# A change to a kernel

A Trainium2 kernel in raw Bass. Each change is traced through the code before it is run; then its result is given, and at the end why.

## The inputs

The reference program's inputs, by name, type and shape:

~~~text
x: float32 [1250, 768]
src: int32 [41250]
dst: int32 [41250]
L0_gnn_Wsrc: float32 [2, 768, 768]
L0_gnn_bsrc: float32 [2, 768]
L0_gnn_Wdst: float32 [2, 768, 768]
L0_gnn_bdst: float32 [2, 768]
L0_gnn_attn: float32 [2, 8, 96]
L0_gnn_ln_w: float32 [2, 768]
L0_gnn_ln_b: float32 [2, 768]
L0_gnn_on_w: float32 [768]
L0_gnn_on_b: float32 [768]
L0_mix_W_qkv: float32 [768, 2304]
L0_mix_b_qkv: float32 [2304]
L0_mix_W_out: float32 [768, 768]
L0_mix_b_out: float32 [768]
L0_ffn_in_weight: float32 [384, 768]
L0_ffn_in_bias: float32 [384]
L0_ffn_out_weight: float32 [384, 768]
~~~

## The kernel

This version passes the check below. Parts that the changes do not touch are left out, as marked.

~~~python
from contextlib import ExitStack, contextmanager
import concourse.bass as bass
from concourse import mybir
F32, BF16, I32 = mybir.dt.float32, mybir.dt.bfloat16, mybir.dt.int32
ALU, ACT, AX = mybir.AluOpType, mybir.ActivationFunctionType, mybir.AxisListType
P = 128
N, D, E = 1250, 768, 41250
LAYERS, H = 2, 8
HD = D // H
NT = -(-N // P)
FULL = N // P
LAST = N - FULL * P
KC = D // P
HALF = D // 2
HK = P // H
HW = HD + 1
QUAD = 4
# ... lines 18 to 24 left out
UNROLL = 4
S = 32
QS = P // S
# ... lines 28 to 34 left out
SPLIT = 3
SP_ROWS = SPLIT * S
THIRD, THIRD_BITS = 171, 9
BANK = 512
# ... lines 39 to 51 left out
    def __init__(self, engine, sem, at=0):
        self.engine, self.sem, self.at = engine, sem, at
    def __call__(self, instruction):
        self.at = self.at + 1
# ... lines 56 to 58 left out
    def sb(name, shape, dtype=F32):
        return ctx.enter_context(nc.sbuf_tensor(name, shape, dtype))
# ... lines 61 to 75 left out
def rows_of(ap, t):
    return ap[:, bass.ds(t, 1), :].rearrange("p o d -> p (o d)")
# ... lines 78 to 82 left out
    def __init__(self, sb, name, sems, count=NT):
        self.count = count
        self.stats = sb(name + "_stats", [P, 2 * count, 6])
        self.mean = sb(name + "_mean", [P, count])
        self.dev = sb(name + "_dev", [P, count, 4])
        self.var = sb(name + "_var", [P, count])
        self.rstd = sb(name + "_rstd", [P, count])
        self.work = sb(name + "_work", [P, count])
        self.stats_done, self.order, self.applied = sems
# ... lines 92 to 116 left out
        for _ in range(ROOT_STEPS):
# ... lines 118 to 240 left out
        at = j * NM
# ... lines 242 to 253 left out
        ident=sb("ident", [P, P]),
        iota_p=sb("iota_p", [P, 1]),
        node_of=sb("node_of", [P, 1]),
        split_of=sb("split_of", [P, 1]),
# ... lines 258 to 263 left out
        src_index=sb("src_index", [P, NM + UNROLL, G], I32),
# ... lines 265 to 278 left out
        table=dram("table", [NT * P, TX]),
# ... lines 280 to 282 left out
def by_head(ap):
    return ap.rearrange("p (g h r) -> p h g r", h=H, r=QUAD)
# ... lines 285 to 294 left out
def places_of(nc, engine, places, m, macros, count=NS):
# ... lines 296 to 305 left out
    def __init__(self, nc, sb):
        self.room = sb("ah_room", [P, 2 * G * TX])
        self.w_src, self.w_loaded = self.room[:, 0:KC * D].rearrange("p (c n) -> p c n", c=KC), nc.alloc_semaphore("ah_w_loaded")
        self.rows = [self.room[:, b * G * TX:(b + 1) * G * TX].rearrange("p (j x) -> p j x", j=G) for b in range(2)]
        self.place = [sb(f"ah_place{b}", [SP_ROWS, ME], BF16) for b in range(2)]
        self.index = [sb(f"ah_index{b}", [P, G], I32) for b in range(UNROLL)]
        self.attn_rows, self.attn_size, self.attn_sign = sb("ah_attn_rows", [KC, P]), sb("ah_attn_size", [P, KC]), sb("ah_attn_sign", [P, KC])
        self.cont_b, self.ends = sb("ah_cont_b", [P, 1], BF16), sb("ah_ends", [P, 2])
        self.pair_sign, self.sign_mask = sb("ah_pair_sign", [P, KC]), sb("ah_sign_mask", [P, KC, H])
# ... lines 315 to 317 left out
        def sb(name, shape, dtype=F32):
            return ctx.enter_context(nc.sbuf_tensor(f"{name}_{layer}", shape, dtype))
# ... lines 320 to 322 left out
        index, attn_size, pair_sign, sign_mask = ahead.index, ahead.attn_size, ahead.pair_sign, ahead.sign_mask
        place = [*ahead.place, *(sb(f"at_place{b}", [SP_ROWS, ME], BF16) for b in range(2, UNROLL))]
        relu = [sb(f"at_relu{c}", [P, ME]) for c in range(KC)]
        flags = [sb(f"at_flags{b}", [P, 2, P], BF16) for b in range(UNROLL)]
        left = [sb(f"at_left{b}", [P, P]) for b in range(2)]
        right, shifted = sb("at_right", [P, P]), sb("at_shifted", [P, P])
# ... lines 329 to 334 left out
        reached, known, apart = sb("at_reached", [P, 1]), sb("at_known", [P, 1]), sb("at_apart", [P, 1])
# ... lines 336 to 338 left out
        turned = [psum(f"at_turned{c}") for c in range(BANKS)]
# ... lines 340 to 344 left out
        local_loaded, flags_loaded, gathered = (
            sems[len(AT_SIGNALS) + k * UNROLL:len(AT_SIGNALS) + (k + 1) * UNROLL] for k in range(3))
# ... lines 347 to 581 left out
                def copy_index(m, b):
                    dve.tensor_copy(index[b][:], rows_of(src_index, m)).then_inc(index_ready, 1)
# ... lines 584 to 659 left out
CUTS = [(at, min(CUT, NT * P - at)) for at in range(0, NT * P, CUT)]
assert CUT <= BANK
class TileLists:
    def __init__(self, keep, sb):
        self.start, self.first = sb("mx_start", [P, NS + 1]), sb("ix_first", [P, NS + 1])
        self.size, self.size_i, self.none = sb("ix_size", [P, NS]), sb("ix_size_i", [P, NS], I32), sb("ix_none", [P, NS])
        self.tile_no, self.step_to = sb("ix_tile_no", [P, COLS]), sb("ix_step", [P, NS - 1])
        self.passed, self.share = sb("ix_passed", [P, COLS, NS - 1]), sb("ix_share", [P, COLS, NS - 1])
        self.split_i, self.quarter = sb("ix_split_i", [P, 1], I32), sb("ix_quarter", [P, COLS], I32)
        self.blk, self.blk_i, self.shift = sb("ix_blk", [P, COLS]), sb("ix_blk_i", [P, COLS], I32), sb("ix_shift", [P, COLS])
        self.base, self.base_i = sb("ix_base", [P, COLS]), sb("ix_base_i", [P, COLS], I32)
        self.base_made, self.lists_made = keep(["ix_base_made", "ix_lists_made"])
# ... lines 672 to 683 left out
        start, first, size, size_i, none, tile_no, step_to = self.start, self.first, self.size, self.size_i, self.none, self.tile_no, self.step_to
# ... lines 685 to 711 left out
def load_and_mix(keep, lists, first_ps, turn_bias, query_products, query_exp, take_query, bias_turned, x, src, dst, W_qkv, b_qkv, nodes_t, kv, wq, q_bias, wq_loaded, q_bias_loaded, nc, nodes, ident, iota_p, node_of, split_of, iota_row,
                 row_valid, head_mask, head_rows, quarter_mask, src_pad, dst_pad, unsorted, **_):
    with ExitStack() as ctx:
        sb = allocator(nc, ctx)
# ... lines 716 to 722 left out
        here, after, falls = sb("mx_here", [EP, ER]), sb("mx_after", [EP, ER]), sb("mx_falls", [EP, ER])
# ... lines 724 to 726 left out
        turned = first_ps[:].rearrange("p b n -> p (b n)")
        key_ps = ctx.enter_context(nc.psum_tensor("mx_key_ps", [P, 2, BANK], F32))
        value_ps = ctx.enter_context(nc.psum_tensor("mx_value_ps", [P, 2, BANK], F32))
        kv_ps = ctx.enter_context(nc.psum_tensor("mx_kv_ps", [P, 2, BANK], F32))
# ... lines 731 to 738 left out
        w_loaded = [keep([f"mx_w_loaded{s}{half}" for half in range(2)]) for s in range(2)]
# ... lines 740 to 827 left out
                def product(t, s, ps, taken, done):
                    if t:
                        pe.wait_ge(taken, t)
                    for half in range(2):
                        if t == 0:
                            pe.wait_ge(w_loaded[s][half], 16)
                        for c in range(KC):
                            last = pe.matmul(ps[:, half, 0:HALF], nodes_t[:, c, t * P:(t + 1) * P], w[s][:, c, half * HALF:(half + 1) * HALF],
                                             start=c == 0, stop=c == KC - 1)
                    last.then_inc(done, 1)
# ... lines 838 to 966 left out
ROWS = 4
def mix_queries_out_and_index(keep, lists, first_ps, room, query, query_products, query_exp, take_query, q_done, q_ready, ahead, Wsrc, W_qkv, kv, wq, wq_loaded, out_loads, x, dst, w_out, out_bias, offset, out_loaded, mixed_t, x_mix, late_mixed, nc, ident, iota_p, node_of, split_of, iota_row, src_index,
                      dst_local, first_dst, still_first, block_of, sum_of, src_pad, dst_pad, local_rows, global_rows, run_flags, block_list, **_):
    with ExitStack() as ctx:
        sb = allocator(nc, ctx)
# ... lines 972 to 974 left out
        before = sb("ix_before", [1, 1])
# ... lines 976 to 985 left out
        row, same, near, diff = (sb("ix_" + s, [1, NM, G]) for s in ("row", "same", "near", "diff"))
        spare = sb("ix_spare", [1, G])
        runs = sb("ix_runs", [P, COLS, 2, P], BF16)
        banks = ctx.enter_context(nc.psum_tensor("mx_banks", [P, 6, BANK], F32))
        num_ps, den_ps = ([banks[:, 2 * k + b, :] for b in range(2)] for k in range(2))
        out_ps, ps = [banks[:, 4:6, :], first_ps[:]], banks[:, 0:3, :]
        zeroed, pair_ready, weighed, out_taken, q_order = keep(["mx2_" + s for s in (
            "zeroed", "pair_ready", "weighed", "out_taken", "order")])
        CH = len(CUTS)
        STEPS = PAIRS * CH
# ... lines 996 to 1000 left out
        gathered = nc.alloc_semaphore("ix_gathered")
# ... lines 1002 to 1221 left out
def turned_nodes(sums):
    return sums[:].rearrange("p s d -> p (s d)")[:, 0:NT * D].rearrange("p (c n) -> p c n", c=KC)
def mix(keep, ahead, sums, Wsrc, x, src, dst, W_qkv, b_qkv, W_out, b_out, on_b, k):
    nc = k["nc"]
    with ExitStack() as ctx:
        sb = allocator(nc, ctx)
# ... lines 1228 to 1230 left out
        first_ps = ctx.enter_context(nc.psum_tensor("mx_first_ps", [P, 2, BANK], F32))
# ... lines 1232 to 1236 left out
        def query_products(pe, k):
# ... lines 1238 to 1240 left out
            for c in range(KC):
                last = pe.matmul(first_ps[:, k % 2, 0:size], wq[f % 2][:, c, :], nodes_t[:, c, at:at + size], start=c == 0, stop=c == KC - 1)
# ... lines 1243 to 1247 left out
        def query_exp(act, k):
            f, size = k // len(CUTS), CUTS[k % len(CUTS)][1]
# ... lines 1250 to 1255 left out
        def take_query(dve, k):
            f, size = k // len(CUTS), CUTS[k % len(CUTS)][1]
# ... lines 1258 to 1264 left out
        w_out, out_bias, offset = sb("mx_wo", [P, KC, D]), sb("mx_bo", [P, D]), sb("mx_offset", [P, D])
# ... lines 1266 to 1271 left out
class RowNorms:
    def __init__(self, nc, sb, name, parts, kinds):
        self.exponent, self.order, self.rooted = sb(name + "_exponent", [P, kinds * max(n for _, n in parts)]), nc.alloc_semaphore(name + "_order"), nc.alloc_semaphore(name + "_rooted")
        self.parts, self.kinds, self.width = parts, kinds, max(n for _, n in parts)
        self.total, self.centre = (sb(f"{name}_{s}", [P, kinds * NT]) for s in ("total", "centre"))
        shape = [P, len(parts) + kinds - 1, kinds * self.width]
        self.spread, self.rstd = sb(name + "_spread", shape), sb(name + "_rstd", shape)
        self.var = sb(name + "_var", shape[0:1] + shape[2:])
    def column(self, ap, t, kind):
        return ap[:, kind * NT + t:kind * NT + t + 1]
    def place(self, ap, t, kind):
        for g, (first, n) in enumerate(self.parts):
# ... lines 1284 to 1287 left out
        return next(g for g, (first, n) in enumerate(self.parts) if first <= t < first + n)
# ... lines 1289 to 1296 left out
    def ready(self, engine, t, kind=0):
        engine.wait_ge(self.rooted, self.part_of(t) * self.kinds + kind + 1)
    def scales(self, step, part, kind=0):
# ... lines 1300 to 1305 left out
class Settle:
    def __init__(self, nc, sb, psum, name, layer, sums, nodes, ident, ln_w, ln_b, norms, spare_ps=None, spared=0):
        self.spare_ps, self.spared = spare_ps, spared
        self.norms, self.parts = norms, norms.parts
        self.layer, self.sums, self.nodes, self.ident, self.ln_w, self.ln_b = layer, sums, nodes, ident, ln_w, ln_b
        self.gain, self.offset = sb(name + "_gain", [P, D]), sb(name + "_offset", [P, D])
        self.mean = [sb(f"{name}_mean{b}", [P, D]) for b in range(2)]
        self.bent = [sb(f"{name}_bent{b}", [P, D]) for b in range(2)]
        self.junk = sb(name + "_junk", [P, D])
        self.inverse = sb(name + "_inverse", [P, H])
        self.moved_ps = psum
        (self.loaded, self.moved, self.order, self.averaged, self.below, self.exp_done, self.lifted, self.settled, self.centred, self.squared,
         self.shrunk, self.finished) = (nc.alloc_semaphore(f"{name}_{s}") for s in (
             "loaded", "moved", "order", "averaged", "below", "exp_done", "lifted", "settled", "centred", "squared", "shrunk", "finished"))
    def target(self, t):
        return self.spare_ps if self.spare_ps is not None and t < self.spared and t % 2 else self.moved_ps
    def load(self, sp):
        sp.dma_start(self.gain[:], self.ln_w[self.layer:self.layer + 1, :].broadcast_to([P, D])).then_inc(self.loaded, 16)
        sp.dma_start(self.offset[:], self.ln_b[self.layer:self.layer + 1, :].broadcast_to([P, D])).then_inc(self.loaded, 16)
    def move(self, pe, t):
        if t >= (2 if self.spare_ps is not None and t < self.spared else 1):
            pe.wait_ge(self.averaged, t - 1 if self.spare_ps is not None and t < self.spared else t)
        for k in range(HH):
            for m in range(HM):
                for q in range(QS):
                    last = pe.matmul(self.target(t)[q * S:(q + 1) * S, k, m * HW:(m + 1) * HW], self.ident[:, m * S:(m + 1) * S],
                                     self.sums[:, q * NT + t, k * HW:(k + 1) * HW], start=True, stop=True)
        last.then_inc(self.moved, 1)
# ... lines 1334 to 1365 left out
    def square(self, act, t):
# ... lines 1367 to 1369 left out
        act.activation(self.junk[:], self.nodes[:, t, :], ACT.Square, bias=self.norms.centre_of(t), accum_out=self.norms.spread_of(t)).then_inc(self.squared, 1)
# ... lines 1371 to 1373 left out
    def close(self, dve, t, total=None):
        dve.wait_ge(self.shrunk, t + 1)
        self.norms.ready(dve, t)
        dve.scalar_tensor_tensor(self.nodes[:, t, :], self.nodes[:, t, :], self.norms.rstd_of(t), self.offset[:], ALU.mult, ALU.add,
                                 accum_out=total).then_inc(self.finished, 1)
TURN_PARTS = ((0, 1), (1, 2), (3, 2), (5, 2), (7, 2), (9, 1))
# ... lines 1380 to 1385 stand in the diff
    return ap.rearrange("p (g x) -> p g x", x=H * QUAD)[:, :, half * H * QUAD // 2:(half + 1) * H * QUAD // 2]
def turnover(layer, ahead, Wsrc, bsrc, Wdst, bdst, attn, ln_w, ln_b, sums, dst_rows, worn, index_ready, place_ready, local_loaded, gathered, nc, ident, split_of, local_rows, nodes, table, head_mask,
             src_index, run_flags, global_rows, **_):
    with ExitStack() as ctx:
        sb = allocator(nc, ctx)
        name = f"pr{layer}"
        room = sums[:].rearrange("p s d -> p (s d)")[:, 0:KC * D]
        w_src, bias = ahead.w_src, [sb(f"{name}_b{s}", [P, D]) for s in range(2)]
        if layer:
            w_dst = room.rearrange("p (c n) -> p c n", c=KC)
            slots = dst_rows[:].rearrange("p s d -> p (s d)").bitcast(F32).rearrange("p (q t c n) -> p q t c n", q=QS, t=NT, n=P)
            node_t = [slots[:, 0:2, t] for t in range(NT)]
        else:
            w_dst = sb(name + "_w_dst", [P, KC, D])[:]
            node_t = [turned_nodes(sums)[:, :, t * P:(t + 1) * P].rearrange("p (q c) n -> p q c n", q=2) for t in range(NT)]
        attn_lin, prod = sb(name + "_attn_lin", [P, D]), sb(name + "_prod", [P, D])
        src_row = [ahead.room[:, KC * D + b * TX:KC * D + (b + 1) * TX] for b in range(2)]
        parts = [sb(f"{name}_parts{b}", [P, SPLIT, D], BF16) for b in range(2)]
        turned = ctx.enter_context(nc.psum_tensor(name + "_turned", [P, 2 * BANK], F32))
        ps = [ctx.enter_context(nc.psum_tensor(f"{name}_ps{b}", [P, 2, BANK], F32)) for b in range(2)]
        moved_ps = ctx.enter_context(nc.psum_tensor(name + "_moved_ps", [P, 2, BANK], F32))
        (dst_w_loaded, attn_loaded, attn_ready, bias_loaded, turned_done, node_t_ready, product_done, product_taken, row_ready, order,
         split_ready, split_done, ones_made) = (nc.alloc_semaphore(f"{name}_{s}") for s in (
             "dst_w_loaded", "attn_loaded", "attn_ready", "bias_loaded", "turned_done", "node_t_ready", "product_done",
             "product_taken", "row_ready", "order", "split_ready", "split_done", "ones_made"))
# ... lines 1411 to 1416 stand in the diff
        held = KC * D if layer else NT * D
        flat = sums[:].rearrange("p s d -> p (s d)")
        def buffer(i):
            return node_t[i % NT]
        with nc.Block() as block:
            @block.gpsimd
            def _(pool):
                for signal in worn:
                    pool.sem_clear(signal)
                pool.sem_inc(fresh, 1)
# ... lines 1427 to 1434 left out
                for c in range(KC):
                    pool.dma_start(ahead.attn_rows[c:c + 1, :], attn.rearrange("l h d -> (l h d)")[layer * D:(layer + 1) * D]
                                 .rearrange("(h c g r) -> c g h r", c=KC, g=HK // QUAD, r=QUAD)[c:c + 1]).then_inc(attn_rows_loaded, 16)
                for j in range(G):
                    quarter, first, last = slice(j * S, (j + 1) * S), 1 + j * NM * P, (j + 1) * NM * P
                    pool.dma_start(ahead.cont_b[quarter], run_flags[0:1, j, 0:1].broadcast_to([S, 1])).then_inc(ends_loaded, 16)
                    for k, at in enumerate((first, last)):
                        pool.dma_start(ahead.ends[quarter, k:k + 1], global_rows[at:at + 1].rearrange("(o e) -> o e", o=1).broadcast_to([S, 1])).then_inc(ends_loaded, 16)
                if settle:
                    for turn in range(2, TURNS - 1):
                        scale(turn)
                    pool.wait_ge(settle.moved, NT)
                    scale(TURNS - 1)
# ... lines 1448 to 1454 stand in the diff
                        pool.sem_inc(rest_cleared, 1)
                        pool.indirect_dma_start(ahead.rows[b][:, j, :], None, table,
                                                bass.IndirectOffsetOnAxis(ahead.index[b][:, j:j + 1], 0)).then_inc(gathered[b], 16)
                if settle:
# ... lines 1459 to 1474 stand in the diff
                    load_w(w_src, Wsrc, ahead.w_loaded)
                sp.dma_start(prod[:], attn.rearrange("l h d -> l (h d)")[layer:layer + 1, :].broadcast_to([P, D])).then_inc(attn_loaded, 16)
                for s, b in enumerate((bsrc, bdst)):
                    sp.dma_start(bias[s][:], b[layer:layer + 1, :].broadcast_to([P, D])).then_inc(bias_loaded, 16)
                if settle:
# ... lines 1480 to 1483 left out
                    for t in range(5, NT):
                        store(t)
                else:
                    load_w(w_dst, Wdst, dst_w_loaded)
                    for t in range(NT):
                        store(t)
# ... lines 1490 to 1499 stand in the diff
                    sp.wait_ge(parts_moved[b], MOVES * NT // 2)
            @block.scalar
            def _(act):
                def copy_turned(i):
                    act.wait_ge(turned_done, i + 1)
                    act.activation(buffer(i), turned[:, 0:D].rearrange("p (q c n) -> p q c n", q=2, n=P), ACT.Copy).then_inc(node_t_ready, 1)
                def split(t):
                    if t > 1:
                        act.wait_ge(parts_moved[t % 2], MOVES * (t // 2))
# ... lines 1509 to 1515 stand in the diff
                if settle:
                    settle.bend(act, 0)
                    settle.square(act, 0)
                    settle.bend(act, 1)
                    for turn in range(TURNS):
                        first, second, third = (turned_in(turn + k) for k in range(3))
# ... lines 1522 to 1530 left out
                        for t in third[0:1]:
                            settle.bend(act, t)
                else:
                    scale_attn()
                for t in range(NT):
# ... lines 1536 to 1542 stand in the diff
                    pe.wait_ge(settle.finished, t + 1)
                    if t:
                        pe.wait_ge(node_t_ready, t)
                    for c in range(KC):
                        last = pe.transpose(turned[:, c * P:(c + 1) * P], nodes[:, t, c * P:(c + 1) * P], ident[:])
                    last.then_inc(turned_done, 1)
                def product(i, w, between=None):
                    if settle and i < NT:
                        pe.wait_ge(node_t_ready, i + 1)
                    if i > 1:
                        pe.wait_ge(product_taken, i - 1)
                    if settle and i == 1:
                        pe.wait_ge(settle.averaged, settle.spared)
                    for half in range(2):
# ... lines 1557 to 1563 stand in the diff
                    coming = turned_in(turn)
                    turn_tile(coming[0])
                    if turn == 0:
                        settle.move(pe, MOVED_FIRST)
                        pe.wait_ge(ahead.w_loaded, 16 * (layer + 1))
                    for n, t in enumerate(coming):
# ... lines 1570 to 1575 left out
                        product(t, w_src, between)
                if settle:
                    for t in range(MOVED_FIRST):
                        settle.move(pe, t)
                    for turn in range(TURNS):
# ... lines 1581 to 1593 stand in the diff
                def add_bias(i, row, offset, ready=()):
                    for half in range(2):
                        heads = slice(half * H // 2, (half + 1) * H // 2)
                        dve.wait_ge(product_done, 2 * i + half + 1)
                        step(dve.tensor_tensor(by_head(row[:, 0:D])[:, heads], ps[i % 2][:, half, 0:HALF].rearrange("p (h g r) -> p h g r", h=H // 2, r=QUAD),
                                               offset[:, half * HALF:(half + 1) * HALF].rearrange("p (h g r) -> p h g r", h=H // 2, r=QUAD), ALU.add))
# ... lines 1600 to 1624 stand in the diff
                    step(dve.tensor_scalar(sign[:], turned_attn, 0.0, None, ALU.is_ge))
                    step(dve.tensor_scalar(sign[:], sign[:], 2.0, -1.0, ALU.mult, ALU.add))
                    for from_, c in JOINED:
                        step(dve.tensor_tensor(ahead.pair_sign[:, c:c + 1], sign[:, from_:from_ + 1], sign[:, c:c + 1], ALU.mult))
                    for c in range(KC):
                        step(dve.tensor_scalar(ahead.sign_mask[:, c, :], head_mask[:], sign[:, c:c + 1], 1.0 - SLOPE, ALU.mult, ALU.mult))
                for b in range(2):
                    dve.memset(src_row[b][:, D:TX], 1.0).then_inc(ones_made, 1)
                dve.wait_ge(ones_made, 2)
                if settle:
# ... lines 1635 to 1641 left out
                    for turn in range(TURNS + 1):
# ... lines 1643 to 1651 left out
                        for t in behind[0:1]:
                            source(t)
                        for t in coming:
                            settle.add(dve, t)
                        for t in behind[1:2]:
                            source(t)
# ... lines 1658 to 1679 stand in the diff
    with ExitStack() as ctx:
        sb = allocator(nc, ctx)
        gain = sb("fi_gain", [P, D])
        y = sb("fi_y", [P, NT, D])
        w_in_rows = sb("fi_w_in_rows", [P, HC, D])
# ... lines 1685 to 1687 left out
        bias = sb("fi_bias", [P, HC])
        shift = sb("fi_shift", [P, NT])
        junk = [sb(f"fi_junk{b}", [P, D]) for b in range(2)]
        node_t = [sb(f"fi_node_t{b}", [P, KC, P]) for b in range(2)]
        hidden = [sb(f"fi_hidden{b}", [P, HC, P]) for b in range(2)]
        turned = ctx.enter_context(nc.psum_tensor("fi_turned", [P, 2 * BANK], F32))
        hidden_ps = [ctx.enter_context(nc.psum_tensor(f"fi_hidden_ps{b}", [P, BANK], F32)) for b in range(2)]
        out_ps = ctx.enter_context(nc.psum_tensor("fi_out_ps", [P, 2, BANK], F32))
        moved_ps = ctx.enter_context(nc.psum_tensor("fi_moved_ps", [P, 2, BANK], F32))
# ... lines 1697 to 1706 left out
        settle = Settle(nc, sb, moved_ps, "se", LAYERS - 1, sums, nodes, ident, ln_w, ln_b, norms, out_ps, AHEAD)
        SETTLED, SUMMED, SCALED = range(3)
        LAST_OF = len(LAST_PARTS) - 1
        def tiles(part):
            return range(2 * part, 2 * part + 2) if 0 <= part < len(LAST_PARTS) else ()
        with nc.Block() as block:
# ... lines 1713 to 1727 left out
            def _(sp):
# ... lines 1729 to 1742 left out
                sp.dma_start(bias[:], in_bias.rearrange("(c p) -> p c", p=P), allow_slow_non_contiguous=True).then_inc(w_out_loaded, 16)
                for g in range(1, LAST_OF):
                    load_y(g)
                for t in range(NT):
                    n = P if t < FULL else LAST
                    sp.wait_ge(added, 2 * t + 2)
                    sp.dma_start(out[t * P:t * P + n, :], y[0:n, t, :]).then_inc(stored, 16)
                sp.wait_ge(stored, 16 * NT)
            @block.scalar
            def _(act):
# ... lines 1753 to 1764 left out
                def normalize(t):
                    act.wait_ge(scaled, t // 2 + 1)
                    act.activation(nodes[:, t, :], y[:, t, :], ACT.Identity, bias=shift[:, t:t + 1], scale=norms.rstd_of(t, SCALED)).then_inc(node_ready, 1)
# ... lines 1768 to 1818 left out
            def _(pe):
                def turn_node(t):
# ... lines 1821 to 1823 left out
                    for c in range(KC):
                        last = pe.transpose(turned[:, c * P:(c + 1) * P], nodes[:, t, c * P:(c + 1) * P], ident[:])
                    last.then_inc(turned_done, 1)
                def hide(t):
# ... lines 1828 to 1830 left out
                    for n in range(HC):
                        for c in range(KC):
                            last = pe.matmul(hidden_ps[t % 2][:, n * P:(n + 1) * P], w_in[:, c, n * P:(n + 1) * P], node_t[t % 2][:, c, :],
                                             start=c == 0, stop=c == KC - 1)
                    last.then_inc(hidden_done, 1)
                def put_out(t):
                    pe.wait_ge(hidden_ready, HC * (t + 1))
                    for half in range(2):
# ... lines 1839 to 1842 left out
                        for c in range(HC):
                            last = pe.matmul(out_ps[:, half, 0:HALF], hidden[t % 2][:, c, :], w_out[:, c, half * HALF:(half + 1) * HALF],
# ... lines 1845 to 1965 left out
        sums = allocator(nc, ctx)("sums", [P, NS + G - 1, HH * HW])
# ... lines 1967 to 1970 left out
            dst_rows = inner.enter_context(nc.sbuf_tensor("dst_rows", [P, NS, D], BF16, side="right"))
            for layer in range(LAYERS):
                turnover(layer, ahead, Wsrc, bsrc, Wdst, bdst, attn, ln_w, ln_b, sums, dst_rows, worn=sems[0:-UNROLL] if layer else worn,
                         index_ready=sems[AT_SIGNALS.index("index_ready")], place_ready=sems[AT_SIGNALS.index("place_ready")],
# ... lines 1975 to 1998 left out
~~~

## The check

Each version is built for the chip and then run in the instruction-level simulator with its race detector on. The run must end, and the outputs must be finite and agree with the reference within bounds. A version can fail by a data race, a semaphore race, a deadlock, NaN or inf, wrong values, a read of memory that it has not written, or a refusal by the build. The simulator fills memory that was never written with NaN and refuses most reads of bytes that still belong to an earlier tile. The race detector takes semaphore waits and drains, with what follows from them, as order. Queue order serves between TensorE's matmuls and transposes, except in the row-tile case below; on another engine it does not order a compute instruction's write after an earlier compute instruction's read, whatever the distance. It also counts as data races, when nothing orders them, two engines on one PSUM bank and 32-partition quadrant, reads included; two matmuls from different row tiles of one tiling mode into one bank and quadrant; and two Pool instructions in which different Q7 cores both read or both write the same 16 partitions, the cores being counted from each operand's start partition. A wait on an engine's compute instruction covers its earlier compute instructions. Most reads of SBUF or PSUM bytes last written under another tensor's name are refused, padding included.

## Change 1, to the kernel above

~~~diff
--- before.py
+++ after.py
@@ -1380,6 +1380,109 @@
 TURNS = len(TURN_PARTS)
 MOVED_FIRST = sum(TURN_PARTS[1])
 assert sum(n for _, n in TURN_PARTS) == NT
+PAIR_TILES, ALONE_TILES = tuple((t, t + 1) for t in range(0, NT - 2, 2)), (NT - 2, NT - 1)
+SOURCE_ORDER = (*ALONE_TILES, *(t for one, two in PAIR_TILES for t in (two, one)))
+DEST_ORDER = (*(t for one, two in PAIR_TILES for t in (two, one)), *ALONE_TILES)
+PIECES, STEPS = 7, 8
+HALF_C = KC // 2
+class Halves:
+    def __init__(self, nc, sb, name, dst_rows, node_t, banks):
+        slots = dst_rows[:].rearrange("p s d -> p (s d)").bitcast(F32).rearrange("p (q t x) -> p q t x", q=QS, t=NT)
+        self.node_t, self.banks = node_t, banks
+        chunks = [slots[:, q, t, :] for t in range(NT - 4) for q in range(2)]
+        spare = [slots[:, q, t, :] for t in range(NT - 4, NT - 2) for q in range(2)] + [slots[:, q, t, :] for t in ALONE_TILES for q in range(QS)]
+        self.w_sums = [[side[n * HALF_C:(n + 1) * HALF_C] for n in range(4)] for side in (chunks, spare)]
+        self.node_sums = [[slots[:, q, t, :].rearrange("p (c n) -> p c n", c=HALF_C) for t, q in ((two, 2), (two, 3), (one, 2), (one, 3))]
+                          for one, two in PAIR_TILES]
+        self.first, self.second, self.third = (sb(f"{name}_part{k}", [P, HALF]) for k in range(3))
+        self.apart = sb(name + "_apart", [P, HALF])
+        self.w_summed, self.nodes_summed, self.piece_done, self.piece_taken = (
+            nc.alloc_semaphore(f"{name}_{signal}") for signal in ("w_summed", "nodes_summed", "piece_done", "piece_taken"))
+    def sum_weights(self, step, side, w):
+        dve = step.engine
+        t1, t2, t3, t4 = self.w_sums[side]
+        for c in range(HALF_C):
+            w11, w12 = w[:, c, 0:HALF], w[:, c, HALF:]
+            w21, w22 = w[:, HALF_C + c, 0:HALF], w[:, HALF_C + c, HALF:]
+            step(dve.tensor_tensor(t1[c], w12, w11, ALU.subtract))
+            step(dve.tensor_tensor(t2[c], w22, t1[c], ALU.subtract))
+            step(dve.tensor_tensor(t3[c], w22, w12, ALU.subtract))
+            step(dve.tensor_tensor(t4[c], w21, t2[c], ALU.subtract))
+        dve.sem_inc(self.w_summed, 1)
+    def sum_nodes(self, step, pair):
+        dve = step.engine
+        one, two = (self.node_t[t] for t in PAIR_TILES[pair])
+        s1, s2, s3, s4 = self.node_sums[pair]
+        step(dve.tensor_tensor(s1, two[:, 0], two[:, 1], ALU.add))
+        step(dve.tensor_tensor(s2, s1, one[:, 0], ALU.subtract))
+        step(dve.tensor_tensor(s3, one[:, 0], two[:, 0], ALU.subtract))
+        step(dve.tensor_tensor(s4, one[:, 1], s2, ALU.subtract))
+        dve.sem_inc(self.nodes_summed, 1)
+    def multiply(self, pe, side, pair, w):
+        k = side * len(PAIR_TILES) + pair
+        a, b, d, e = self.banks[k % 2]
+        one, two = (self.node_t[t] for t in PAIR_TILES[pair])
+        s1, s2, s3, s4 = ([each[:, c] for c in range(HALF_C)] for each in self.node_sums[pair])
+        t1, t2, t3, t4 = self.w_sums[side]
+        x11, x12, x21, x22 = ([x[:, half, c] for c in range(HALF_C)] for x in (one, two) for half in range(2))
+        w11, w21 = ([w[:, half * HALF_C + c, 0:HALF] for c in range(HALF_C)] for half in range(2))
+        w22 = [w[:, HALF_C + c, HALF:] for c in range(HALF_C)]
+        def piece(into, left, right):
+            for c in range(HALF_C):
+                last = pe.matmul(into, left[c], right[c], start=c == 0, stop=c == HALF_C - 1)
+            last.then_inc(self.piece_done, 1)
+        if k > 1:
+            pe.wait_ge(self.piece_taken, STEPS * (k - 1))
+        piece(a, x11, w11)
+        pe.wait_ge(self.w_summed, side + 1)
+        pe.wait_ge(self.nodes_summed, pair + 1)
+        piece(b, s2, t2)
+        piece(d, s1, t1)
+        pe.wait_ge(self.piece_taken, STEPS * k + 1)
+        piece(a, x12, w21)
+        pe.wait_ge(self.piece_taken, STEPS * k + 2)
+        piece(b, s3, t3)
+        piece(e, x22, t4)
+        pe.wait_ge(self.piece_taken, STEPS * k + 5)
+        piece(d, s4, w22)
+    def opening(self, step, side, pair, offset):
+        dve, k = step.engine, side * len(PAIR_TILES) + pair
+        a, b, d, e = self.banks[k % 2]
+        dve.wait_ge(self.piece_done, PIECES * k + 1)
+        step(dve.tensor_tensor(self.first[:], a, offset[:, HALF:], ALU.add))
+        dve.sem_inc(self.piece_taken, 1)
+        dve.wait_ge(self.piece_done, PIECES * k + 2)
+        step(dve.tensor_tensor(self.second[:], b, self.first[:], ALU.add))
+        dve.sem_inc(self.piece_taken, 1)
+    def middle(self, step, side, pair, row_one, row_two):
+        dve, k = step.engine, side * len(PAIR_TILES) + pair
+        a, b, d, e = self.banks[k % 2]
+        step(dve.tensor_tensor(self.first[:], self.first[:], self.apart[:], ALU.add))
+        dve.wait_ge(self.piece_done, PIECES * k + 4)
+        step(dve.tensor_tensor(half_of(row_one, 0), by_rows(a), by_rows(self.first[:]), ALU.add))
+        dve.sem_inc(self.piece_taken, 1)
+        dve.wait_ge(self.piece_done, PIECES * k + 5)
+        step(dve.tensor_tensor(self.third[:], b, self.second[:], ALU.add))
+        dve.sem_inc(self.piece_taken, 1)
+        step(dve.tensor_tensor(half_of(row_two, 1), by_rows(d), by_rows(self.third[:]), ALU.add))
+        step(dve.tensor_tensor(self.second[:], d, self.second[:], ALU.add))
+        dve.sem_inc(self.piece_taken, 1)
+        step(dve.tensor_tensor(self.third[:], self.third[:], self.apart[:], ALU.add))
+        dve.sem_inc(self.piece_taken, 1)
+    def closing_two(self, step, side, pair, row_two):
+        dve, k = step.engine, side * len(PAIR_TILES) + pair
+        dve.wait_ge(self.piece_done, PIECES * k + 6)
+        step(dve.tensor_tensor(half_of(row_two, 0), by_rows(self.banks[k % 2][3]), by_rows(self.third[:]), ALU.add))
+        dve.sem_inc(self.piece_taken, 1)
+    def closing_one(self, step, side, pair, row_one):
+        dve, k = step.engine, side * len(PAIR_TILES) + pair
+        dve.wait_ge(self.piece_done, PIECES * k + 7)
+        step(dve.tensor_tensor(half_of(row_one, 1), by_rows(self.banks[k % 2][2]), by_rows(self.second[:]), ALU.add))
+        dve.sem_inc(self.piece_taken, 1)
+def half_of(row, half):
+    return by_head(row[:, 0:D])[:, half * H // 2:(half + 1) * H // 2]
+def by_rows(ap):
+    return ap.rearrange("p (h g r) -> p h g r", h=H // 2, r=QUAD)
 def turned_in(turn):
     return range(TURN_PARTS[turn][0], sum(TURN_PARTS[turn])) if 0 <= turn < TURNS else ()
 def heads_half(ap, half):
@@ -1411,6 +1514,12 @@
         row_stored, parts_moved = ([nc.alloc_semaphore(f"{name}_{s}{b}") for b in range(2)] for s in ("row_stored", "parts_moved"))
         settle = Settle(nc, sb, moved_ps, f"se{layer}", layer - 1, sums, nodes, ident, ln_w, ln_b, RowNorms(nc, sb, name + "_norms", TURN_PARTS, 1), ps[1], 3) if layer else None
         dst_row = settle.junk if layer else sb(name + "_dst_row", [P, D])
+        halves = None if layer else Halves(nc, sb, name, dst_rows, node_t, (
+            [ps[b][:, half, 0:HALF] for b in range(2) for half in range(2)],
+            [*(moved_ps[:, half, 0:HALF] for half in range(2)), *(turned[:, half * BANK:half * BANK + HALF] for half in range(2))]))
+        sources, dests = (SOURCE_ORDER, DEST_ORDER) if halves else (range(NT), range(NT))
+        dst_row_of = [dst_row, prod] if halves else [dst_row, dst_row]
+        turned_attn, attn_taken = moved_ps[:, 0, BANK - KC:], nc.alloc_semaphore(name + "_attn_taken")
         attn_rows_loaded, attn_turned, ends_loaded, fresh, rest_cleared, sums_cleared = (nc.alloc_semaphore(f"{name}_{s}") for s in (
             "attn_rows_loaded", "attn_turned", "ends_loaded", "fresh", "rest_cleared", "sums_cleared"))
         MOVES = QS * 16
@@ -1448,7 +1557,10 @@
                 pool.memset(flat[:, held:], 0.0).then_inc(rest_cleared, 1)
                 for b in range(2):
                     pool.wait_ge(row_stored[b], 16 * NT // 2)
-                pool.wait_ge(product_done, 2 * NT)
+                if halves:
+                    pool.wait_ge(halves.piece_done, PIECES * len(PAIR_TILES))
+                else:
+                    pool.wait_ge(product_done, 2 * NT)
                 pool.wait_ge(index_ready, UNROLL)
                 for b in range(2):
                     for j in range(G):
@@ -1459,16 +1571,21 @@
                     pool.wait_ge(product_done, 4 * NT)
                     pool.memset(flat[:, 0:held], 0.0).then_inc(sums_cleared, 1)
                 else:
-                    for t in range(NT):
-                        pool.wait_ge(product_done, 2 * (NT + t + 1))
+                    for pair, tiles in enumerate(PAIR_TILES):
+                        pool.wait_ge(halves.piece_done, PIECES * (len(PAIR_TILES) + pair + 1))
+                        for t in tiles:
+                            pool.memset(turned_nodes(sums)[:, :, t * P:(t + 1) * P], 0.0).then_inc(sums_cleared, 1)
+                    for n, t in enumerate(ALONE_TILES):
+                        pool.wait_ge(product_done, 2 * (len(ALONE_TILES) + n + 1))
                         pool.memset(turned_nodes(sums)[:, :, t * P:(t + 1) * P], 0.0).then_inc(sums_cleared, 1)
             @block.sync
             def _(sp):
                 def load_w(into, w, loaded):
                     sp.dma_start(into, w[layer].rearrange("(c p) n -> p c n", p=P)).then_inc(loaded, 16)
-                def store(t):
-                    sp.wait_ge(row_ready, t + 1)
-                    sp.dma_start(table[t * P:(t + 1) * P, :], src_row[t % 2][:]).then_inc(row_stored[t % 2], 16)
+                def store(n):
+                    t = sources[n]
+                    sp.wait_ge(row_ready, n + 1)
+                    sp.dma_start(table[t * P:(t + 1) * P, :], src_row[n % 2][:]).then_inc(row_stored[n % 2], 16)
                 if settle:
                     settle.load(sp)
                 if settle:
@@ -1490,10 +1607,10 @@
                 sp.wait_ge(fresh, 1)
                 for b in range(2):
                     sp.dma_start(ahead.place[b][:], local_rows[b:b + 1].rearrange("o j e -> o (j e)").broadcast_to([SP_ROWS, ME])).then_inc(local_loaded[b], 16)
-                for t in range(NT):
-                    sp.wait_ge(split_done, 2 * (SPLIT * t + SPLIT))
-                    for q in range(QS if t + 1 < NT else QS // 2):
-                        sp.dma_start(dst_rows[0:SP_ROWS, t + q * NT, :], parts[t % 2][q * S:(q + 1) * S, :, :]).then_inc(parts_moved[t % 2], 16)
+                for n, t in enumerate(dests):
+                    sp.wait_ge(split_done, 2 * (SPLIT * n + SPLIT))
+                    for q in range(QS if n + 1 < NT else QS // 2):
+                        sp.dma_start(dst_rows[0:SP_ROWS, t + q * NT, :], parts[n % 2][q * S:(q + 1) * S, :, :]).then_inc(parts_moved[n % 2], 16)
                 sp.wait_ge(ends_loaded, 16 * 3 * G)
                 for b in range(2):
                     sp.wait_ge(row_stored[b], 16 * NT // 2)
@@ -1509,7 +1626,7 @@
                     for s in range(SPLIT):
                         for half in range(2):
                             act.wait_ge(split_ready, 2 * (SPLIT * t + s) + half + 1)
-                            act.activation(heads_half(parts[t % 2][:, s, :], half), heads_half(dst_row[:], half), ACT.Copy).then_inc(split_done, 1)
+                            act.activation(heads_half(parts[t % 2][:, s, :], half), heads_half(dst_row_of[t % 2][:], half), ACT.Copy).then_inc(split_done, 1)
                 def scale_attn():
                     act.wait_ge(attn_loaded, 16)
                     act.activation(by_head(attn_lin[:]), prod[:].rearrange("p (h g r) -> p h g r", h=H, r=QUAD), ACT.Copy, scale=SLOPE).then_inc(attn_ready, 1)
@@ -1536,7 +1653,7 @@
                     split(t)
                 act.wait_ge(split_done, 2 * SPLIT * NT)
                 for q in range(QS // 2, QS):
-                    act.dma_start(dst_rows[0:SP_ROWS, NT - 1 + q * NT, :], parts[(NT - 1) % 2][q * S:(q + 1) * S, :, :]).then_inc(parts_moved[(NT - 1) % 2], 16)
+                    act.dma_start(dst_rows[0:SP_ROWS, dests[-1] + q * NT, :], parts[(NT - 1) % 2][q * S:(q + 1) * S, :, :]).then_inc(parts_moved[(NT - 1) % 2], 16)
             @block.tensor
             def _(pe):
                 def turn_tile(t):
@@ -1557,7 +1674,17 @@
                         if half and between:
                             between()
                         for c in range(KC):
-                            last = pe.matmul(ps[i % 2][:, half, 0:HALF], buffer(i)[:, c // (KC // 2), c % (KC // 2)], w[:, c, half * HALF:(half + 1) * HALF],
+                            last = pe.matmul(ps[i % 2][:, half, 0:HALF], buffer(i)[:, c // HALF_C, c % HALF_C], w[:, c, half * HALF:(half + 1) * HALF],
+                                             start=c == 0, stop=c == KC - 1)
+                        last.then_inc(product_done, 1)
+                def turn_attn():
+                    pe.wait_ge(attn_rows_loaded, 16 * KC)
+                    pe.transpose(turned_attn, ahead.attn_rows[:], ident[0:KC, 0:KC]).then_inc(attn_turned, 1)
+                def lone_product(n, w):
+                    tile = node_t[ALONE_TILES[n % 2]]
+                    for half in range(2):
+                        for c in range(KC):
+                            last = pe.matmul(ps[n % 2][:, half, 0:HALF], tile[:, c // HALF_C, c % HALF_C], w[:, c, half * HALF:(half + 1) * HALF],
                                              start=c == 0, stop=c == KC - 1)
                         last.then_inc(product_done, 1)
                 def first_pass(turn):
@@ -1581,13 +1708,25 @@
                         first_pass(turn)
                 else:
                     pe.wait_ge(ahead.w_loaded, 16 * (layer + 1))
+                    lone_product(0, w_src)
+                    turn_attn()
+                    lone_product(1, w_src)
+                    pe.wait_ge(product_taken, len(ALONE_TILES))
+                    halves.multiply(pe, 0, 0, w_src)
+                    pe.wait_ge(attn_taken, 1)
+                    for pair in range(1, len(PAIR_TILES)):
+                        halves.multiply(pe, 0, pair, w_src)
+                pe.wait_ge(dst_w_loaded, 16)
+                if settle:
+                    turn_attn()
                     for t in range(NT):
-                        product(t, w_src)
-                pe.wait_ge(dst_w_loaded, 16)
-                pe.wait_ge(attn_rows_loaded, 16 * KC)
-                pe.transpose(moved_ps[:, 0, 0:KC], ahead.attn_rows[:], ident[0:KC, 0:KC]).then_inc(attn_turned, 1)
-                for t in range(NT):
-                    product(NT + t, w_dst)
+                        product(NT + t, w_dst)
+                else:
+                    for pair in range(len(PAIR_TILES)):
+                        halves.multiply(pe, 1, pair, w_dst)
+                    pe.wait_ge(halves.piece_taken, STEPS * (2 * len(PAIR_TILES) - 1))
+                    lone_product(2, w_dst)
+                    lone_product(3, w_dst)
             @block.vector
             def _(dve):
                 step, settling = Link(dve, order), Link(dve, settle.order) if settle else None
@@ -1600,25 +1739,63 @@
                         for signal in ready:
                             dve.sem_inc(signal, 1)
                     dve.sem_inc(product_taken, 1)
-                def source(t):
-                    row = src_row[t % 2]
-                    if t > 1:
-                        dve.wait_ge(row_stored[t % 2], 16 * (t // 2))
-                    add_bias(t, row, bias[0])
+                def stored(n):
+                    if n > 1:
+                        dve.wait_ge(row_stored[n % 2], 16 * (n // 2))
+                def linear_part(n):
+                    row = src_row[n % 2]
                     step(dve.tensor_tensor(prod[:], row[:, 0:D], attn_lin[:], ALU.mult))
                     step(dve.tensor_reduce(row[:, D + 1::QUAD], by_head(prod[:]), AX.XY, ALU.add))
                     dve.sem_inc(row_ready, 1)
+                def source(t):
+                    stored(t)
+                    add_bias(t, src_row[t % 2], bias[0])
+                    linear_part(t)
+                def split_up(n):
+                    for s in range(SPLIT - 1):
+                        for half in range(2):
+                            dve.wait_ge(split_done, 2 * (SPLIT * n + s) + half + 1)
+                            rest = heads_half(dst_row_of[n % 2][:], half)
+                            step(dve.tensor_tensor(rest, rest, heads_half(parts[n % 2][:, s, :], half), ALU.subtract))
+                            dve.sem_inc(split_ready, 1)
                 def destination(t):
                     add_bias(NT + t, dst_row, bias[1], (split_ready,))
-                    for s in range(SPLIT - 1):
-                        for half in range(2):
-                            dve.wait_ge(split_done, 2 * (SPLIT * t + s) + half + 1)
-                            rest = heads_half(dst_row[:], half)
-                            step(dve.tensor_tensor(rest, rest, heads_half(parts[t % 2][:, s, :], half), ALU.subtract))
-                            dve.sem_inc(split_ready, 1)
+                    split_up(t)
                     dve.wait_ge(split_done, 2 * (SPLIT * t + SPLIT))
+                def spare_sums(offset):
+                    step(dve.tensor_tensor(halves.apart[:], offset[:, 0:HALF], offset[:, HALF:], ALU.subtract))
+                def source_pair(pair):
+                    at = len(ALONE_TILES) + 2 * pair
+                    halves.opening(step, 0, pair, bias[0])
+                    if pair + 1 < len(PAIR_TILES):
+                        halves.sum_nodes(step, pair + 1)
+                    stored(at + 1)
+                    stored(at)
+                    halves.middle(step, 0, pair, src_row[1], src_row[0])
+                    halves.closing_two(step, 0, pair, src_row[0])
+                    linear_part(at)
+                    halves.closing_one(step, 0, pair, src_row[1])
+                    linear_part(at + 1)
+                def destination_pair(pair):
+                    at = 2 * pair
+                    if pair:
+                        dve.wait_ge(split_done, 2 * SPLIT * at)
+                    halves.middle(step, 1, pair, dst_row_of[1], dst_row_of[0])
+                    halves.closing_two(step, 1, pair, dst_row_of[0])
+                    dve.sem_inc(split_ready, 2)
+                    split_up(at)
+                    halves.closing_one(step, 1, pair, dst_row_of[1])
+                    dve.sem_inc(split_ready, 2)
+                    if pair + 1 < len(PAIR_TILES):
+                        halves.opening(step, 1, pair + 1, bias[1])
+                    split_up(at + 1)
+                def lone_destination(n):
+                    at = 2 * len(PAIR_TILES) + n
+                    dve.wait_ge(split_done, 2 * SPLIT * (at - 1))
+                    add_bias(len(ALONE_TILES) + n, dst_row_of[n], bias[1], (split_ready,))
+                    split_up(at)
                 def turn_attn():
-                    size, sign, turned_attn = ahead.attn_size, ahead.attn_sign, moved_ps[:, 0, 0:KC]
+                    size, sign = ahead.attn_size, ahead.attn_sign
                     dve.wait_ge(attn_turned, 1)
                     step(dve.tensor_scalar(size[:], turned_attn, -1.0, None, ALU.mult))
                     step(dve.tensor_tensor(size[:], turned_attn, size[:], ALU.max))
@@ -1658,22 +1835,50 @@
                         for t in later[0:1]:
                             take(t)
                 else:
+                    dve.wait_ge(ahead.w_loaded, 16)
+                    halves.sum_weights(step, 0, w_src)
+                    halves.sum_nodes(step, 0)
                     dve.wait_ge(bias_loaded, 32)
                     dve.wait_ge(attn_ready, 1)
-                    for t in range(NT):
-                        source(t)
-                destination(0)
-                dve.wait_ge(fresh, 1)
-                for b in range(UNROLL):
-                    dve.tensor_copy(ahead.index[b][:], rows_of(src_index, b)).then_inc(index_ready, 1)
-                destination(1)
-                turn_attn()
-                destination(2)
-                for b in range(2):
-                    dve.wait_ge(local_loaded[b], 16)
-                    dve.tensor_scalar(ahead.place[b][:], ahead.place[b][:], split_of[0:SP_ROWS], None, ALU.is_equal).then_inc(place_ready, 1)
-                for t in range(3, NT):
-                    destination(t)
+                    spare_sums(bias[0])
+                    source(0)
+                    turn_attn()
+                    dve.sem_inc(attn_taken, 1)
+                    source(1)
+                    dve.wait_ge(dst_w_loaded, 16)
+                    for pair in range(len(PAIR_TILES)):
+                        source_pair(pair)
+                        if pair == 0:
+                            halves.sum_weights(step, 1, w_dst)
+                    spare_sums(bias[1])
+                    halves.opening(step, 1, 0, bias[1])
+                def copy_index():
+                    dve.wait_ge(fresh, 1)
+                    for b in range(UNROLL):
+                        dve.tensor_copy(ahead.index[b][:], rows_of(src_index, b)).then_inc(index_ready, 1)
+                def first_places():
+                    for b in range(2):
+                        dve.wait_ge(local_loaded[b], 16)
+                        dve.tensor_scalar(ahead.place[b][:], ahead.place[b][:], split_of[0:SP_ROWS], None, ALU.is_equal).then_inc(place_ready, 1)
+                if settle:
+                    destination(0)
+                    copy_index()
+                    destination(1)
+                    turn_attn()
+                    destination(2)
+                    first_places()
+                    for t in range(3, NT):
+                        destination(t)
+                else:
+                    copy_index()
+                    destination_pair(0)
+                    destination_pair(1)
+                    first_places()
+                    destination_pair(2)
+                    destination_pair(3)
+                    lone_destination(0)
+                    lone_destination(1)
+                    dve.wait_ge(split_done, 2 * SPLIT * NT)
 LAST_PARTS = tuple((t, 2) for t in range(0, NT, 2))
 AHEAD = 6
 def finish(on_w, in_weight, in_bias, out_weight, W_out, out, ln_w, ln_b, sums, nc, ident, nodes, x_mix, late_mixed, **_):
~~~

### Trace

1. The diff, hunk by hunk.
   - Hunk 1 adds `Halves`: a two-level product scheme with 7 pieces and 8 `piece_taken` increments per tile pair. It has scratch in `dst_rows`, four [P, 384] tiles and four semaphores.
   - Hunk 2 adds bank lists, tile orders, `dst_row_of` and `attn_taken`, and moves `turned_attn` to columns 506:512 of `moved_ps` bank 0.
   - Hunks 3 and 4 (Pool) wait on `piece_done` before the gathers and before clearing `sums`.
   - Hunks 5 to 8 (SP, ACT) index stores and moves by `sources` and `dests`, and split from `dst_row_of[t % 2]`.
   - Hunks 9 and 10 (PE) add `lone_product`, `turn_attn` and `multiply`.
   - Hunks 11 and 12 (DVE) add the pair routines and a layer 0 sequence. Layer 1 keeps its own.

2. Algebra. s1=A21+A22, s2=s1-A11, s3=A11-A21, s4=A12-s2; t1=B12-B11, t2=B22-t1, t3=B22-B12, t4=B21-t2, which is the negated usual term.
   - `opening` leaves first=P1+hi and second=P1+s2t2+hi.
   - `middle` adds `apart`=lo-hi to first, so row_one half 0 = A12B21+A11B11+lo: C11.
   - third=second+s3t3, and row_two half 1 adds s1t1: C22. second gains s1t1, and third gains `apart`.
   - `closing_two` adds A22t4 (sign already negated): C21. `closing_one` adds s4B22: C12.
   - All four blocks carry the right bias half, so the values are right up to fp32 rounding.

3. Shapes. `slots` gives [P, 384] per (q, t), and `node_sums` views it as [P, 3, 128], matching `two[:, 0]`. `by_rows` gives [P, 4, 24, 4], equal to `half_of`. Every DVE add from the banks has one PSUM and one SBUF input, so the PSUM page's limit of one PSUM tensor input holds. Pieces are 384 columns, inside one 512-column bank.

4. Does scratch overlap within `dst_rows`? Slot (q,t) is exactly `dst_rows[:, t + q*NT]`.
   - Source weight sums take q 0..1, t 0..5 (12 slots).
   - Dest weight sums take q 0..1 at t 6,7 and all q at t 8,9 (4+8=12).
   - Node sums take q 2..3, t 0..7.
   The sets are disjoint, and layer 0's `node_t` lies in `sums`.

5. Do the final moves overwrite scratch still needed? `dests` is 1,0,3,2,5,4,7,6,8,9.
   - First trip: t=1 covers s1, s2 of pair 0 and old source weight slots. SP waits `split_done` 6, behind `split_ready`, behind `closing_two`'s `piece_done` 7*4+6=34. Pieces 2 and 3, which read s2 and s1, are earlier. Then t=0 holds s3, s4 and follows `closing_one`'s 35.
   - Last pair: t=7 holds (7,0) of t1 and (7,1) of t2, read by pieces 3 and 2 of k=7 before piece 6. Tile 6 follows piece 7. Tiles 8 and 9 hold t2 to t4 slots, all read by then.
   The two-before-one order is what protects s4.

6. Bank reuse in `multiply`. Banks per k: even k uses ps[0], ps[1]; odd k uses `moved_ps`, `turned`.
   - k=0: `a` is rewritten only after `piece_taken` 1 (first read it), `b` after 2, `d` after 5. The fifth increment follows both reads of `d` in `middle`.
   - k=2: waits 8*(2-1)=8, so k=0 is closed, `e` included.
   - k=7: waits 48, so k=5 is closed.
   - Entry to k=0: `product_taken` 2 shows both lone products were read. Entry to k=1: `attn_taken` 1 follows the DVE's reads of `turned_attn`.
   - `lone_product(2)` waits 56, so k=6, the last user of `ps`, is closed.

7. Could PE and DVE wait on each other?
   - DVE issues weight sums and pair 0 node sums first. PE's lone products need only loads. `source(0)`, `turn_attn`, `source(1)` consume `product_done` 1..4 and `attn_turned`.
   - `opening` for k=0 needs pieces 1, 2, whose sums are ready; `sum_nodes(1)` precedes `middle`, giving `nodes_summed` 2 for k=1.
   - At k=4, PE waits 24, reached inside source pair 2, and `w_summed` 2, given after source pair 0. Each k emits its 8 increments before the next `opening`.
   No cycle appears.

8. Stores. `sources` is 8,9,1,0,3,2,5,4,7,6. For pair 0, n=2 is tile 1 in src_row[0] and n=3 is tile 0 in src_row[1], as `middle(..., src_row[1], src_row[0])` has it. `stored(3)` and `stored(2)` each wait 16, one store per parity. The final waits of 80 equal five stores each.

9. Split counts. Each tile gets 2 from closing (or `add_bias`) plus 4 from `split_up`, so 6.
   - n=1: ACT waits 7, 8, supplied by `closing_one`.
   - Pair 1 writes both rows after `split_done` 12.
   - n=8: starts from 48, waits 49, and `add_bias` index 2 waits `product_done` 5, 6 from `lone_product(2)`. Its row is free at `split_done` 42.
   - n=9 waits 48 for `prod`.
   `sem_inc(split_ready, 2)` follows stepped writes, and a wait for 1 is merely met by 2. The Trainium skill gives 1 as the compute increment; this is a sequencer increment, and the printed code does not show the builder's limit.
   `prod` as a row is safe: its loader and ACT reader precede `attn_ready`, and later reads are stepped.

10. Pool. Gathers overwrite `ahead.room`, including `w_src`. `piece_done` 28 covers the lone products earlier on PE, and DVE's `sum_weights` reads are ordered by `w_summed`. `src_row` reads are ended by `row_stored`. Clearing pair 0 waits 35, tiles 8 and 9 wait `product_done` 6 and 8. `sum_nodes` reads are ordered through `nodes_summed` to PE. `sums_cleared` still totals 10.

11. Layer 1. `halves` is None, orders are `range(NT)`, and `dst_row_of` repeats `dst_row`, so the counts are as before. `turned_attn` changes only columns in the same bank, and `turn_attn` keeps its place before the dest products.

12. Space and semaphores. Layer 0 gains 6144 bytes per partition and the two layers gain six semaphores. Allocations left out prevent forming either total; that stays a residual risk.

13. Weighing: no fault is found. The riskiest access is the move into `dst_rows` over live scratch. `dve.wait_ge(self.piece_done, PIECES * k + 6)` with the two-then-one order of `DEST_ORDER` closes it. The forecast is a pass, with space the main doubt.

Verdict before the run: it passes the check (chance of passing: 82 in 100).

### Result

The version passed the check. It also gave the right result on a Trainium2 chip.

## Why change 1 passed

A near version failed with a data race:

~~~text
PsumBankConflict: PSUM bank conflict (core 0): DVE READ(pr0_moved_ps) and the earlier PE WRITE(pr0_moved_ps) both use PSUM bank 6, partitions 0-31, and nothing orders them: the earlier instruction is PE instruction #767 and engine DVE is only synchronized with PE instructions through #761.
Prior Instruction I-3172 :  PE Matmult out=[dt.float32@pr0_moved_ps_set:[[1024, 128], [1, 384]]] in=[dt.float32@pr0_w_dst_set+3840:[[4608, 128], [1, 384]], dt.float32@sums_set+6656:[[8342, 128], [1, 128]]] start_tensor_calc=False stop_tensor_calc=True tile_size=(128, 128) tile_position=(0, 0)  update:S[pr0_piece_done]++1
[cut]
~~~

From that version to this one:

~~~diff
--- before.py
+++ after.py
@@ -1520,5 +1520,5 @@
         sources, dests = (SOURCE_ORDER, DEST_ORDER) if halves else (range(NT), range(NT))
         dst_row_of = [dst_row, prod] if halves else [dst_row, dst_row]
-        turned_attn = moved_ps[:, 0, BANK - KC:]
+        turned_attn, attn_taken = moved_ps[:, 0, BANK - KC:], nc.alloc_semaphore(name + "_attn_taken")
         attn_rows_loaded, attn_turned, ends_loaded, fresh, rest_cleared, sums_cleared = (nc.alloc_semaphore(f"{name}_{s}") for s in (
             "attn_rows_loaded", "attn_turned", "ends_loaded", "fresh", "rest_cleared", "sums_cleared"))
@@ -1678,4 +1678,7 @@
                                              start=c == 0, stop=c == KC - 1)
                         last.then_inc(product_done, 1)
+                def turn_attn():
+                    pe.wait_ge(attn_rows_loaded, 16 * KC)
+                    pe.transpose(turned_attn, ahead.attn_rows[:], ident[0:KC, 0:KC]).then_inc(attn_turned, 1)
                 def lone_product(n, w):
                     tile = node_t[ALONE_TILES[n % 2]]
@@ -1707,12 +1710,14 @@
                     pe.wait_ge(ahead.w_loaded, 16 * (layer + 1))
                     lone_product(0, w_src)
+                    turn_attn()
                     lone_product(1, w_src)
                     pe.wait_ge(product_taken, len(ALONE_TILES))
-                    for pair in range(len(PAIR_TILES)):
+                    halves.multiply(pe, 0, 0, w_src)
+                    pe.wait_ge(attn_taken, 1)
+                    for pair in range(1, len(PAIR_TILES)):
                         halves.multiply(pe, 0, pair, w_src)
                 pe.wait_ge(dst_w_loaded, 16)
-                pe.wait_ge(attn_rows_loaded, 16 * KC)
-                pe.transpose(turned_attn, ahead.attn_rows[:], ident[0:KC, 0:KC]).then_inc(attn_turned, 1)
                 if settle:
+                    turn_attn()
                     for t in range(NT):
                         product(NT + t, w_dst)
@@ -1838,4 +1843,6 @@
                     spare_sums(bias[0])
                     source(0)
+                    turn_attn()
+                    dve.sem_inc(attn_taken, 1)
                     source(1)
                     dve.wait_ge(dst_w_loaded, 16)
@@ -1866,5 +1873,4 @@
                     copy_index()
                     destination_pair(0)
-                    turn_attn()
                     destination_pair(1)
                     first_places()
~~~

It could most easily have broken at `turned_attn`, which lies in the same `moved_ps` bank as piece `a` of every odd pair. In the passing version PE turns it between the lone products. DVE reads it right after `source(0)`, then does `dve.sem_inc(attn_taken, 1)`. PE does `pe.wait_ge(attn_taken, 1)` before pair 1, the first pair to write `moved_ps`.

The near version turned it after the source pairs and read it after `destination_pair(0)`, with no wait back to PE. That routine had already run `opening` for k=5, whose first increment makes 41 and lets PE start piece 4 into `a`. PE #767 matches it: `w_dst` offset 3840 is chunk 5, `sums` offset 6656 is chunk 5 of tile 2, so `piece(a, x12, w21)`, last chunk. #761 is two pieces of three matmuls earlier, the end of piece 2, which `opening` waits for. The cut message names no DVE instruction, but between `opening`'s wait for piece 2 and `middle`'s wait for piece 4 of k=5 only `turn_attn` reads that bank on DVE, so it is the reader.

The columns are disjoint (0 to 383 against 506 to 511), but the bank and quadrant rule decides, given by the PSUM page and the message. By that page two engines there at the same time collide on hardware too; the near version's chip behaviour is not run.

The trace in hindsight. The forecast was right. Step 6 decided it: "`attn_taken` 1 follows the DVE's reads of `turned_attn`" closes exactly the near version's conflict. Step 13 ranked the `dst_rows` moves as riskiest instead; that hazard is also closed, as step 5 shows.

Step 1 is false in numbering: "Hunks 9 and 10 (PE)" and "Hunks 11 and 12 (DVE)". The diff has 11 hunks; PE is 8 and 9, DVE 10 and 11, and the SP and ACT hunks run from the later part of 4 to 7. Its "two-level product scheme" is one level: each pair is cut once into two-by-two blocks, which gives the 7 pieces. No verdict rested on either.

Step 9's doubt about `sem_inc(split_ready, 2)` and step 12's about space and semaphores, which rested on left-out allocations, are settled by the pass for the build and simulator; the chip run gave the right result too.

To carry over. When a change gives a PSUM bank a second use in disjoint columns, list each engine's accesses by bank and quadrant, and find the wait that makes TensorE's next write there follow the other engine's last read.
